# A change to a kernel

A Trainium2 kernel in raw Bass for eight cores. Each change is traced through the code before it is run; then its result is given, and at the end why.

## The inputs

The reference program's inputs, by name, type and shape, before any split over the cores:

~~~text
x: float32 [32, 64, 256]
ctx_2048: float32 [32, 64, 256]
L0_xattn_gamma: float32 [64]
L0_xattn_beta: float32 [64]
L0_xattn_Wq: float32 [512, 64]
L0_xattn_bq: float32 [512]
L0_xattn_Wkv: float32 [1024, 64]
L0_xattn_bkv: float32 [1024]
L0_xattn_Wo: float32 [64, 512]
L0_xattn_bo: float32 [64]
L1_xattn_ln1_w: float32 [256]
L1_xattn_ln1_b: float32 [256]
L1_xattn_ln2_w: float32 [256]
L1_xattn_ln2_b: float32 [256]
L1_xattn_maa_x: float32 [256]
L1_xattn_maa_w: float32 [256]
L1_xattn_maa_k: float32 [256]
L1_xattn_maa_v: float32 [256]
L1_xattn_maa_r: float32 [256]
L1_xattn_maa_g: float32 [256]
L1_xattn_maa_w1: float32 [256, 160]
L1_xattn_maa_w2: float32 [5, 32, 256]
L1_xattn_time_decay: float32 [256]
L1_xattn_decay_w1: float32 [256, 64]
L1_xattn_decay_w2: float32 [64, 256]
L1_xattn_faaaa: float32 [32, 8, 1]
L1_xattn_Wr: float32 [256, 256]
L1_xattn_Wk: float32 [256, 256]
L1_xattn_Wv: float32 [256, 256]
L1_xattn_Wg: float32 [256, 256]
L1_xattn_Wo: float32 [256, 256]
L1_xattn_gn_w: float32 [256]
L1_xattn_gn_b: float32 [256]
L1_xattn_fmaa_k: float32 [256]
L1_xattn_fmaa_r: float32 [256]
L1_xattn_fWk: float32 [256, 256]
L1_xattn_fWr: float32 [256, 256]
L1_xattn_fWv: float32 [256, 256]
~~~

## The kernel

This version passes the check below. Parts that the changes do not touch are left out, as marked.

~~~python
import numpy as np
import concourse.bass as bass
from concourse import mybir
from concourse.alu_op_type import AluOpType as ALU
from contextlib import ExitStack
from typing import Callable, NamedTuple
FP32 = mybir.dt.float32
FR = mybir.dt.float32r
BF16 = mybir.dt.bfloat16
ACT = mybir.ActivationFunctionType
CORES = 8
B_ALL, L, C = 32, 64, 256
B = B_ALL // CORES
P = 128
PAIRS = B // 2
CC = 64
HP = 4
H = 2 * HP
QT = C // P
UNITS = B * HP
T = B * L
TT = T // P
CT = C // P
HS = 8
MAA = 5
MD = 32
DD = 64
EPS = 1e-5
VECTORS = ["ln1_w", "ln1_b", "ln2_w", "ln2_b", "maa_x", "maa_w", "maa_k", "maa_v", "maa_r", "maa_g",
           "time_decay", "faaaa", "gn_w", "gn_b", "fmaa_k", "fmaa_r"]
SQUARES = ["Wr", "Wk", "Wv", "Wg", "Wo", "fWk", "fWr", "fWv"]
FIELDS0 = [("block", P), ("gamma", 1), ("beta", 1), ("wq", HP * CC), ("wk", HP * CC), ("bq", 2 * HP),
           ("wv", HP * CC), ("wo", HP * CC), ("bv", HP), ("bo", 1), ("ident", P)]
FIELDS = [*[(n, CT) for n in VECTORS],
# ... lines 35 to 37 left out
def offsets(fields):
    at, out = 0, {}
    for name, width in fields:
        out[name] = (at, width)
        at += width
    return out, at
OFF, WIDTH = offsets(FIELDS)
OFF0, WIDTH0 = offsets(FIELDS0)
PARTS0 = [0, OFF0["wq"][0], OFF0["wv"][0], WIDTH0]
def build(nc, dram):
    with ExitStack() as es:
        def sb(name, shape, dtype=FP32):
            return es.enter_context(nc.sbuf_tensor(name, shape, dtype))
        def sem(name):
            return es.enter_context(nc.semaphore(name))
# ... lines 53 to 55 left out
        with nc.Block() as program:
            @program.sync
            def _(sp):
                for layer in (first, second):
                    layer.sync(sp)
            @program.gpsimd
            def _(pool):
                for layer in (first, second):
                    layer.gpsimd(pool)
            @program.vector
            def _(dve):
                for layer in (first, second):
                    layer.vector(dve)
            @program.scalar
            def _(act):
                for layer in (first, second):
                    layer.scalar(act)
            @program.tensor
            def _(pe):
                for layer in (first, second):
                    layer.tensor(pe)
# ... lines 77 to 82 left out
class Shared:
    def __init__(self, nc, es, sb, sem):
        self.psum = es.enter_context(nc.psum_tensor("psum", [P, 8 * 512], FP32))
# ... lines 86 to 93 left out
        self.norm1 = Norm(sb, sem, "time")
# ... lines 95 to 104 left out
    def decay(self, c):
        return by_sample(self.banks[4 + c][:, T:2 * T])
    def par(self, name, *dims):
        at, width = OFF[name]
        v = self.params[:, at:at + width]
        return v.rearrange("p (a b) -> p a b", a=dims[0]) if dims else v
    def keep_clock(self, nc, bank, n):
        for _ in range(n):
            nc.tensor.matmul(bank[:, :], self.idle[:, 0:P], self.idle[:, :], start=True, stop=True)
class Norm:
# ... lines 115 to 119 left out
        self.xa = sb("xa_" + name, [P, CT, B, L + 1])
# ... lines 121 to 130 left out
    def moments(self, nc, dve, X, j):
        nc.vector.bn_stats(self.stat[:, j, :], X[:, j, :]).then_inc(self.stats_done, 1)
        dve.wait_ge(self.stats_done, j + 1)
        nc.vector.bn_aggr(self.mom[:, j, :], self.stat[:, j, :]).then_inc(self.moments_done, 1)
    def inverse_std(self, nc, act, eps, j):
        act.wait_ge(self.moments_done, j + 1)
        nc.scalar.activation(self.rstd[:, j:j + 1], self.mom[:, j, 1:2], ACT.Ln, bias=eps[:, 0:1])\
            .then_inc(self.log_done, 1)
        act.wait_ge(self.log_done, j + 1)
        nc.scalar.activation(self.rstd[:, j:j + 1], self.rstd[:, j:j + 1], ACT.Exp, scale=-0.5)\
            .then_inc(self.rstd_done, 1)
    def normalise(self, nc, dve, X, j):
        dve.wait_ge(self.rstd_done, j + 1)
        nc.vector.tensor_scalar(self.xh[:, j, :], X[:, j, :], self.mom[:, j, 0:1], self.rstd[:, j:j + 1],
                                ALU.subtract, ALU.mult).then_inc(self.normalised, 1)
    def turn(self, nc, pe, banks, ident, tokens):
        for j in tokens:
            pe.wait_ge(self.normalised, j + 1)
            for c in range(CT):
                ins = nc.tensor.transpose(banks[c][:, j * P:(j + 1) * P], self.xh[:, j, c * P:(c + 1) * P],
                                          ident[:, :])
                if j == tokens[-1]:
                    ins.then_inc(self.turned, 1)
    def tokens_before(self, c, tokens):
        return by_sample(self.sx[:, c, :])[:, tokens, :], self.xa[:, c, tokens, 0:L], self.xa[:, c, tokens, 1:L + 1]
    def affine(self, nc, act, banks, weight, bias, samples, done=0):
        for c in range(CT):
            act.wait_ge(self.turned, done + c + 1)
            nc.scalar.activation(self.xa[:, c, samples, 1:L + 1], by_sample(banks[c][:, 0:T])[:, samples, :],
                                 ACT.Identity, scale=weight[:, c:c + 1], bias=bias[:, c:c + 1])\
                .then_inc(self.affine_done, 1)
    def diff(self, nc, dve, c, samples, done=0):
        dve.wait_ge(self.affine_done, done + CT)
        dve.wait_ge(self.state_in, 1)
        difference, before, token = self.tokens_before(c, samples)
        nc.vector.tensor_tensor(difference, before, token, ALU.subtract).then_inc(self.diff_done, 1)
def by_sample(t):
    return t.rearrange("p (b l) -> p b l", l=L)
PAIR_SAMPLES = [slice(0, 2), slice(2, 4)]
def low_differences(nc, dve, shared, pair):
    for c in range(CT):
        shared.norm1.diff(nc, dve, c, PAIR_SAMPLES[pair], CT * pair)
def low_sums(nc, dve, shared, pair):
    N1 = shared.norm1
    samples, done = PAIR_SAMPLES[pair], CT * pair
    for c in range(CT):
        dve.wait_ge(N1.diff_done, done + c + 1)
        difference, _, token = N1.tokens_before(c, samples)
        nc.vector.scalar_tensor_tensor(by_sample(shared.xx[:, c, :])[:, samples, :], difference,
                                       shared.par("maa_x")[:, c:c + 1], token, ALU.mult, ALU.add)\
            .then_inc(shared.low_input, 1)
def low_products(nc, pe, shared, pair, low_banks):
    maa_w1 = shared.par("maa_w1", CT)
    for bank, cols in zip(low_banks, (slice(0, P), slice(P, P + MD))):
        for ci in range(CT):
            pe.wait_ge(shared.low_input, CT * pair + ci + 1)
            ins = nc.tensor.matmul(bank, maa_w1[:, ci, cols], shared.xx[:, ci, pair * P:(pair + 1) * P],
                                   start=ci == 0, stop=ci == CT - 1)
        ins.then_inc(shared.low_product, 1)
def attention(nc, sb, sem, shared, dram):
    banks, X, ident, norm1 = shared.banks, shared.X, shared.ident, shared.norm1
    p0 = sb("params0_sb", [P, WIDTH0])
    def par0(name, *dims):
        at, width = OFF0[name]
        t = p0[:, at:at + width]
        return t.rearrange("p (a b) -> p a b", a=dims[0]) if dims else t
    wq, wk, wv, wo = (par0(n, HP, CC) for n in ("wq", "wk", "wv", "wo"))
    bq, bv, block = par0("bq", HP, 2), par0("bv"), par0("block")
    SCALE = CC ** -0.5
    HALF = [slice(0, CC), slice(CC, P)]
    HALF_PAIRS = [(h, copy) for h in range(2) for copy in range(2)]
# ... lines 202 to 217 left out
    PROBS = 2
# ... lines 219 to 231 left out
    def scores(g, h):
        return banks[2 * (g % 2) + h]
    def both_scores(g):
        first = shared.psum[:, 4 * (g % 2) * C:4 * (g % 2 + 1) * C]
        return first.rearrange("p (a n) -> p a n", n=C)
    def by_head(bank):
        return bank[:, :].rearrange("p (h c) -> p h c", h=H)
    def blocks(bank):
        return bank[:, :].rearrange("p (b q) -> p b q", q=CC)
    def row_half(g, r):
        return pT[:, g % 2, :, :, :].rearrange("p h k (a r q) -> p (h k a) r q", a=QT, r=2)[:, :, r, :]
# ... lines 243 to 270 left out
    recip_ready = sem("recip_ready")
    norm_ready = sem("norm_ready")
# ... lines 273 to 285 left out
    IN_SLOT = {1: ("z", 1), 3: ("qq", 4), 4: ("qq", 5), 5: ("z", 2), 6: ("qq", 6), 7: ("qq", 7), 9: ("z", 3),
               12: ("ln", 0)}
    RESIDUALS = {5: 0, 9: 1}
    def product_banks(kind, n):
        if kind == "qq" and n in (1, 2, 3):
            return (banks[2], banks[3]) if n == 1 else (spare, banks[6])
        return turned
    def sync(sp):
        sp.dma_start(X[:, :, :], dram["x_dram"].rearrange("(a s) l n -> (s l) a n", s=2)).then_inc(loaded_x, 16)
        for half in range(2):
            sp.dma_start(cd[HALF[half], :, :], dram["ctx_dram"].rearrange("b l n -> l b n"))\
                .then_inc(loaded_cd[half], 16)
        last = slice(*PARTS0[2:4])
        sp.dma_start(p0[:, last], dram["params0_dram"][:, last]).then_inc(loaded0[2], 16)
        for loaded in (loaded0[1], *loaded_cd, loaded0[2]):
            sp.wait_ge(loaded, 16)
        sp.dma_start(shared.shift[:, :, :, :], dram["shift_dram"]).then_inc(loaded_shift, 16)
        sp.dma_start(shared.state[:, :, :, :], dram["state_dram"]).then_inc(loaded_state, 16)
        sp.dma_start(shared.params[:, :], dram["params_dram"]).then_inc(loaded_params, 16)
    def gpsimd(pool):
        pool.wait_ge(loaded0[2], 16)
        nc.gpsimd.tensor_copy(ident[:, :], par0("ident")).then_inc(ident_copied, 1)
        def normalise(g, h):
            s = g % 2
            pool.wait_ge(recip_ready, 2 * g + h + 1)
            for q in range(QT):
                n = 2 * h + q
                if g == UNITS - 1 and n == 2 * QT - 1:
                    break
                row = probs[:, g % PROBS, h, q, :]
                nc.gpsimd.tensor_scalar(row, row, recip[:, s, n:n + 1], 1.0, ALU.mult, ALU.mult)\
                    .then_inc(norm_ready, 1)
        for g in range(UNITS):
            for h in range(2):
                normalise(g, h)
            if g == UNITS // 2 + 1:
                pool.wait_ge(loaded_shift, 16)
                nc.gpsimd.tensor_copy(norm1.xa[:, :, :, 0], shared.shift[:, 1, :, :]).then_inc(norm1.state_in, 1)
                nc.gpsimd.tensor_copy(shared.norm2.xa[:, :, :, 0], shared.shift[:, 0, :, :])\
                    .then_inc(shared.norm2.state_in, 1)
                pool.wait_ge(loaded_params, 16)
                at = OFF["gn_w"][0]
                nc.gpsimd.tensor_scalar(shared.gn_half.rearrange("p a c -> p (a c)"),
                                        shared.params[:, at:at + 2 * CT], 0.5, 0.0, ALU.mult, ALU.add)\
                    .then_inc(shared.constants_ready, 1)
    def vector(dve):
# ... lines 332 to 345 left out
        dve.wait_ge(gn_offsets, 2)
        nc.vector.tensor_tensor(spread[:, :], spread[:, :], var, ALU.add).then_inc(gn_offsets, 1)
        dve.wait_ge(gn_rstd, 1)
        nc.vector.tensor_scalar(gn_scale[:, :], rstd[:, :], par0("gamma"), None, ALU.mult).then_inc(gn_affine, 1)
        dve.wait_ge(gn_affine, 1)
        nc.vector.tensor_tensor(shift_neg[:, :], gn_scale[:, :], block_mean, ALU.mult).then_inc(gn_affine, 1)
# ... lines 352 to 355 left out
        for p in range(PAIRS):
            nc.vector.tensor_scalar(xn[:, p, :], X[:, p, :], gn_scale[:, p:p + 1], gn_shift[:, p:p + 1],
                                    ALU.mult, ALU.add).then_inc(xn_ready, 1)
        dve.wait_ge(bias_folded, 1)
        for h in range(2):
# ... lines 361 to 363 left out
        def row_max(g):
            dve.wait_ge(scores_ready, g + 1)
            nc.vector.tensor_reduce(neg_max[:, g % 2, :], both_scores(g), mybir.AxisListType.X, ALU.max, negate=True)\
                .then_inc(max_ready, 1)
        def invert_sums(g, h):
            s, cols = g % 2, slice(2 * h, 2 * h + 2)
            dve.wait_ge(probs_ready, 4 * g + 2 * h + 2)
            nc.vector.reciprocal(recip[:, s, cols], sums[:, s, cols]).then_inc(recip_ready, 1)
        def take(kind, n):
            bank = product_banks(kind, n)
            if kind == "qq":
                p, v = divmod(n, HP)
                dve.wait_ge(qq_full, n + 1)
                nc.vector.tensor_scalar(qq[:, 2 * p + 1, v, :], bank[1][:, 0:C], qq_bias[:, v:v + 1], None, ALU.add)\
                    .then_inc(qq_by_dve, 1)
            elif kind == "ln":
                dve.wait_ge(norm1.turned, CT)
                nc.vector.tensor_scalar(norm1.xa[:, 1, PAIR_SAMPLES[0], 1:L + 1], by_sample(bank[1][:, 0:P]),
                                        shared.par("ln1_w")[:, 1:2], shared.par("ln1_b")[:, 1:2], ALU.mult, ALU.add)\
                    .then_inc(norm1.affine_done, 1)
            else:
                dve.wait_ge(z_full, n + 1)
                nc.vector.tensor_copy(z[:, n, 1, :, :], by_head(bank[1])).then_inc(z_by_dve, 1)
        def take_pT(g):
            dve.wait_ge(turned_ready, g + 1)
            if g > 1:
                dve.wait_ge(attended, g - 1)
            nc.vector.tensor_copy(row_half(g, 1), blocks(turned[1])).then_inc(pT_by_dve, 1)
        def add_residual(m, part):
            i, s = divmod(m, 2)
            rows = HALF[s]
            if part == 0:
                dve.wait_ge(attended, HP * (m + 1))
                nc.vector.scalar_tensor_tensor(X[rows, i, :], acc[s][0:CC], out_bias[rows, 0:1], X[rows, i, :],
                                               ALU.add, ALU.add).then_inc(first_added, 1)
            else:
                dve.wait_ge(first_added, m + 1)
                nc.vector.tensor_tensor(X[rows, i, :], acc[s][CC:P], X[rows, i, :], ALU.add)\
                    .then_inc(residual_added, 1)
# ... lines 403 to 407 left out
        dve.wait_ge(bias_out_summed, 1)
        nc.vector.tensor_tensor(out_bias[:, :], par0("bo"), bias_out, ALU.add).then_inc(out_bias_ready, 1)
        invert_sums(0, 0)
        take("z", 0)
        invert_sums(0, 1)
        take("qq", 3)
        for g in range(UNITS):
# ... lines 415 to 431 left out
            if g == UNITS // 2:
                dve.wait_ge(loaded_state, 16)
                nc.vector.tensor_reduce(shared.state_sum[:, :, :], shared.state.rearrange("p c t b -> p c b t"),
                                        mybir.AxisListType.X, ALU.add).then_inc(shared.state_centred, 1)
                dve.wait_ge(shared.state_centred, 1)
                for c in range(CT):
# ... lines 438 to 450 left out
        last = probs[:, (UNITS - 1) % PROBS, 1, QT - 1, :]
        nc.vector.tensor_scalar(last, last, recip[:, (UNITS - 1) % 2, n:n + 1], None, ALU.mult).then_inc(last_norm, 1)
        take_pT(UNITS - 1)
        for part in range(2):
# ... lines 455 to 476 left out
        def exps(g, h):
            s = g % 2
            act.wait_ge(max_ready, g + 1)
            if g >= PROBS:
                act.wait_ge(turned_ready, g - PROBS + 1)
            for q in range(QT):
                n = 2 * h + q
                nc.scalar.activation(probs[:, g % PROBS, h, q, :], scores(g, h)[:, q * C:(q + 1) * C], ACT.Exp,
                                     bias=neg_max[:, s, n:n + 1], accum_out=sums[:, s, n:n + 1])\
                    .then_inc(probs_ready, 1)
        def take(kind, n):
            bank = product_banks(kind, n)
            if kind == "qq":
                p, v = divmod(n, HP)
                act.wait_ge(qq_full, n + 1)
                nc.scalar.activation(qq[:, 2 * p, v, :], bank[0][:, 0:C], ACT.Identity, bias=qq_bias[:, v:v + 1])\
                    .then_inc(qq_by_act, 1)
            elif kind == "ln":
                act.wait_ge(norm1.turned, CT)
                nc.scalar.activation(norm1.xa[:, 0, PAIR_SAMPLES[0], 1:L + 1], by_sample(bank[0][:, 0:P]),
                                     ACT.Identity, scale=shared.par("ln1_w")[:, 0:1],
                                     bias=shared.par("ln1_b")[:, 0:1]).then_inc(norm1.affine_done, 1)
            else:
                act.wait_ge(z_full, n + 1)
                nc.scalar.copy(z[:, n, 0, :, :], by_head(bank[0])).then_inc(z_by_act, 1)
        def take_pT(g):
            act.wait_ge(turned_ready, g + 1)
            if g > 1:
                act.wait_ge(attended, g - 1)
            nc.scalar.copy(row_half(g, 0), blocks(turned[0])).then_inc(pT_by_act, 1)
# ... lines 507 to 532 left out
    def tensor(pe):
# ... lines 534 to 536 left out
        pe.wait_ge(stats_done, 2 * PAIRS)
        nc.tensor.matmul(block_mean, block, moments[:, :, 0], start=True, stop=True).then_inc(gn_means, 1)
        shared.keep_clock(nc, turned[1], 2)
        pe.wait_ge(gn_offsets, 3)
        nc.tensor.matmul(block_var, block, spread[:, :], start=True, stop=True).then_inc(gn_vars, 1)
        shared.keep_clock(nc, turned[1], 2)
        pe.wait_ge(loaded0[1], 16)
# ... lines 544 to 553 left out
        def wait_taken(kind, n):
            if kind == "ln":
                pe.wait_ge(norm1.affine_done, CT)
            else:
                pe.wait_ge(qq_by_act if kind == "qq" else z_by_act, n + 1)
                pe.wait_ge(qq_by_dve if kind == "qq" else z_by_dve, n + 1)
        def product(kind, n):
            bank = product_banks(kind, n)
            if kind == "qq":
                p, v = divmod(n, HP)
                pe.wait_ge(xn_ready, p + 1)
                if n == 0:
                    pe.wait_ge(wqk_ready, 2)
                for s in range(2):
                    ins = nc.tensor.matmul(bank[s][:, 0:C], wqk[HALF[s], v, :, :], xn[HALF[s], p, :],
                                           start=True, stop=True)
                ins.then_inc(qq_full, 1)
            elif kind == "ln":
                norm1.turn(nc, pe, bank, ident, [0])
            else:
                if n == 0:
                    for loaded in loaded_cd:
                        pe.wait_ge(loaded, 16)
                for k in range(QT):
                    ins = nc.tensor.matmul(bank[k][:, :], cd[HALF[k], n, k * P:(k + 1) * P], wz[HALF[k], :, :, :],
                                           start=True, stop=True)
                ins.then_inc(z_full, 1)
# ... lines 581 to 677 left out
        attend(UNITS - 1)
    return Layer(sync, gpsimd, vector, scalar, tensor)
def low_banks_of(shared, pair):
    first, second = ((2, 3), (7, 6))[pair]
    return shared.banks[first][:, 0:P], shared.banks[second][0:MD, T:T + P]
def rwkv(nc, sb, sem, shared, dram):
    par, banks, X, ident = shared.par, shared.banks, shared.X, shared.ident
    N1, N2, a = shared.norm1, shared.norm2, shared.a
    ones8, mean8, centre8 = par("ones8"), par("mean8"), par("centre8")
    spread, gather = par("spread", HS), par("gather", 2)
    maa_w1, maa_w2, maa_w2g = par("maa_w1", CT), par("maa_w2"), par("maa_w2g")
    decay_w1, decay_w2 = par("decay_w1", CT), par("decay_w2")
    W = {n: par(n, CT) for n in SQUARES}
    vec = {n: par(n) for n in VECTORS}
    low1 = sb("low1", [P, T])
    low2 = sb("low2", [MD, T])
    xj = [sb(f"xj{j}", [P, CT, T]) for j in range(MAA)]
    dh = sb("dh", [DD, T])
    we = sb("we", [P, CT, T])
    r, k, v1, g, uk, own, yd, sq, rstd = (
        sb(n, [P, CT, T]) for n in ("r", "k", "v1", "g", "uk", "own", "yd", "sq", "group_rstd"))
    RING = 8
    GROUP = 4
    LAG = 3
    VRING = 2
    s = sb("s", [P, RING, T])
    rs = sb("rs", [P, RING, T])
    spread_copy = sb("spread_copy", [P, 2, T])
    fk, fr = (sb(n, [P, CT, T]) for n in ("fk", "fr"))
    kk = sb("kk", [P, TT, CT * P])
    rr = sb("rr", [P, TT, C])
    names = ["low_tanh", "mix_product", "g_mix_product", "mix_difference", "w_mixed", "k_mixed", "v_mixed",
             "r_mixed", "g_mixed",
             "decay_low", "decay_tanh", "decay_product", "decay_rate", "decay_ready", "k_product", "k_taken",
             "v_product", "v_taken", "r_product", "r_taken", "ruk_ready", "ruk_summed",
             "own_ready", "gate_product", "gate_tanh", "gate_ready", "v_spread", "kv_by_dve", "kv_by_pool", "spread_copied", "state_ready",
             "rs_by_pool", "rs_by_dve", "rs_summed", "squared", "group_var", "group_log", "group_rstd",
             "scaled", "gated", "output_product", "residual_added", "affine_by_dve",
             "key_input", "receptance_input", "key_product",
             "key_relu", "key_squared", "receptance_product", "receptance_tanh", "value_product", "value_gated",
             "output_ready", "stored"]
    S = {n: sem("l1_" + n) for n in names}
    decay_low = banks[6][0:DD, 0:T]
    bank = [bank[:, 0:T] for bank in banks]
    y = [bank[0], bank[1]]
    turn1 = [bank[4], bank[5]]
    turn2 = [[bank[0], bank[1]], [bank[7], bank[6]]]
    g_mix_bank = [bank[0], bank[1]]
    PAIR_TOKENS = [slice(0, P), slice(P, T)]
    k_bank, v_bank, decay_bank, r_bank = [bank[7], bank[7]], [bank[4], bank[5]], [bank[5], bank[6]], [bank[6], bank[7]]
    ruk_bank, gate_bank = [bank[7], bank[7]], [bank[6], bank[4]]
    v_banks = [bank[2], bank[3]]
    var_bank = [banks[7][:, 0:T], banks[7][:, T:T + P], banks[5][:, 0:P]]
    TOKENS = [slice(0, P), slice(P, T)]
    PARTS = [(0, slice(0, T)), (1, TOKENS[0]), (1, TOKENS[1])]
    output_bank = [bank[2], bank[3]]
    key_bank, receptance_bank = [bank[4], bank[5]], [bank[0], bank[1]]
    VALUES = [(0, slice(0, C), bank[2]), (1, slice(0, P), bank[3][:, 0:P]), (1, slice(P, C), bank[4][:, 0:P])]
    MIX = ("w", "k", "v", "r", "g")
    SRC = {"w": 0, "k": 1, "v": 2, "r": 3, "g": 4}
    BY_PAIR = ("w", "v", "k")
    DIFFERENCES = [*[(name, c, pair) for pair in range(PAIRS) for name in BY_PAIR for c in range(CT)],
                   *[(name, c, None) for name in ("r", "g") for c in range(CT)]]
    def mix_bank(name, c, pair):
        if name == "g":
            return g_mix_bank[c]
        tokens = slice(0, T) if pair is None else PAIR_TOKENS[pair]
        return banks[SRC[name]][:, c * T:(c + 1) * T][:, tokens]
    def difference_count(name, pair, c=CT - 1):
        return DIFFERENCES.index((name, c, pair)) + 1
    STEPS = [(c, t) for c in range(CT) for t in range(HS)]
    NS = len(STEPS)
    RS_BY_DVE = (NS - 1,)
    KV_BY_POOL = (3, 6, 9, 12)
    SPREADS = [0, 1, 3, 2, 4, 6, 5, 7, 9, 8, 10, 12, 11, 13, 14, 15]
    def spread_bank(n):
        return v_banks[SPREADS.index(n) % VRING]
    def kv_before(n):
        return sum(1 for m in range(n + 1) if m not in KV_BY_POOL)
    def wait_spread_taken(engine, n):
        if n in KV_BY_POOL:
            engine.wait_ge(S["spread_copied"], KV_BY_POOL.index(n) + 1)
        else:
            engine.wait_ge(S["kv_by_dve"], kv_before(n))
    def count(step, group):
        return sum(1 for n in range(step + 1) if (n in RS_BY_DVE) == group)
    def groups_before(n):
        return (n - RING) // GROUP + 1
    def wait_rs(engine, n):
        by_dve = n in RS_BY_DVE
        engine.wait_ge(S["rs_by_dve" if by_dve else "rs_by_pool"], count(n, by_dve))
    def tiles_by_sample(t):
        return t.rearrange("p c (b l) -> p c b l", b=B)
    def sync(sp):
        for b in range(TT):
            sp.wait_ge(S["output_ready"], sum(1 for piece in VALUES if piece[0] <= b))
            sp.dma_start(dram["out_dram"][b], X[:, b, :]).then_inc(S["stored"], 16)
        sp.wait_ge(S["stored"], 16 * TT)
    def gpsimd(pool):
        for c in range(CT):
            pool.wait_ge(S["mix_difference"], difference_count("r", None, c))
            x = by_sample(xj[SRC["r"]][:, c, :])
            nc.gpsimd.tensor_tensor(x, x, N1.xa[:, c, :, 1:L + 1], ALU.add).then_inc(S["r_mixed"], 1)
        def products_with_k(n):
            c = STEPS[n][0]
            at = KV_BY_POOL.index(n)
            pool.wait_ge(S["spread_copied"], at + 1)
            pool.wait_ge(S["k_taken"], c + 1)
            nc.gpsimd.tensor_tensor(a[:, n, :, 1:L], by_sample(spread_copy[:, at % 2, :])[:, :, 0:L - 1],
                                    by_sample(k[:, c, :])[:, :, 0:L - 1], ALU.mult).then_inc(S["kv_by_pool"], 1)
        def add_token_g(c):
            pool.wait_ge(S["mix_difference"], difference_count("g", None, c))
            x = by_sample(xj[SRC["g"]][:, c, :])
            nc.gpsimd.tensor_tensor(x, x, N1.xa[:, c, :, 1:L + 1], ALU.add).then_inc(S["g_mixed"], 1)
        for n, (c, t) in enumerate(STEPS):
            if n + 2 in KV_BY_POOL:
                products_with_k(n + 2)
            if n in (5, 6):
                add_token_g(n - 5)
            if n in RS_BY_DVE:
                continue
            pool.wait_ge(S["state_ready"], n + 1)
            if n == 0 or t == 0:
                pool.wait_ge(S["r_taken"], c + 1)
            if n >= RING:
                pool.wait_ge(S["rs_summed"], GROUP * groups_before(n))
            nc.gpsimd.tensor_tensor(rs[:, n % RING, :], r[:, c, :], s[:, n % RING, :], ALU.mult)\
                .then_inc(S["rs_by_pool"], 1)
    def vector(dve):
        def mixed(dst, N, weight, c, done, samples):
            nc.vector.scalar_tensor_tensor(by_sample(dst[:, c, :])[:, samples, :],
                                           by_sample(N.sx[:, c, :])[:, samples, :],
                                           vec[weight][:, c:c + 1], N.xa[:, c, samples, 1:L + 1],
                                           ALU.mult, ALU.add).then_inc(done, 1)
        dve.wait_ge(shared.constants_ready, 1)
        dve.wait_ge(shared.state_centred, 1 + CT)
        def add_token(name, pair):
            dve.wait_ge(S["mix_difference"], difference_count(name, pair))
            tokens, samples = (slice(0, T), slice(0, B)) if pair is None else (PAIR_TOKENS[pair], PAIR_SAMPLES[pair])
            x = xj[SRC[name]][:, :, tokens].rearrange("p c (b l) -> p c b l", l=L)
            nc.vector.tensor_tensor(x, x, N1.xa[:, :, samples, 1:L + 1], ALU.add).then_inc(S[name + "_mixed"], 1)
        def mix_difference(name, c, pair):
            tokens = slice(0, T) if pair is None else PAIR_TOKENS[pair]
            if name == "g":
                dve.wait_ge(S["g_mix_product"], c + 1)
            else:
                dve.wait_ge(S["mix_product"], PAIRS if pair is None else pair + 1)
            nc.vector.scalar_tensor_tensor(xj[SRC[name]][:, c, tokens], mix_bank(name, c, pair),
                                           vec["maa_" + name][:, c:c + 1], N1.sx[:, c, tokens],
                                           ALU.add, ALU.mult).then_inc(S["mix_difference"], 1)
        for c in range(CT):
            mix_difference("w", c, 0)
        N1.normalise(nc, dve, X, 1)
        add_token("w", 0)
        mix_difference("v", 0, 0)
        dve.wait_ge(N1.turned, CT + 1)
        nc.vector.tensor_scalar(N1.xa[:, 0, PAIR_SAMPLES[1], 1:L + 1], by_sample(turn1[0][:, P:T]),
                                vec["ln1_w"][:, 0:1], vec["ln1_b"][:, 0:1], ALU.mult, ALU.add)\
            .then_inc(N1.affine_done, 1)
        low_differences(nc, dve, shared, 1)
        low_sums(nc, dve, shared, 1)
        mix_difference("v", 1, 0)
        for c in range(CT):
            mix_difference("k", c, 0)
        add_token("v", 0)
        add_token("k", 0)
        for name in BY_PAIR:
            for c in range(CT):
                mix_difference(name, c, 1)
            add_token(name, 1)
        def take_k():
            dve.wait_ge(S["k_product"], 1)
            nc.vector.tensor_copy(k[:, 0, :], k_bank[0]).then_inc(S["k_taken"], 1)
        def ruk(c):
            dve.wait_ge(S["r_taken"], c + 1)
            nc.vector.scalar_tensor_tensor(uk[:, c, :], k[:, c, :], vec["faaaa"][:, c:c + 1], r[:, c, :],
                                           ALU.mult, ALU.mult).then_inc(S["ruk_ready"], 1)
        def own_part(c):
            dve.wait_ge(S["ruk_summed"], c + 1)
            dve.wait_ge(S["v_taken"], c + 1)
            nc.vector.tensor_tensor(own[:, c, :], ruk_bank[c], v1[:, c, :], ALU.mult).then_inc(S["own_ready"], 1)
        def gate(c):
            dve.wait_ge(S["gate_tanh"], c + 1)
            nc.vector.scalar_tensor_tensor(g[:, c, :], g[:, c, :], 1.0, gate_bank[c], ALU.add, ALU.mult)\
                .then_inc(S["gate_ready"], 1)
        def products_with_r(n):
            c = STEPS[n][0]
            dve.wait_ge(S["state_ready"], n + 1)
            if n >= RING:
                dve.wait_ge(S["rs_summed"], GROUP * groups_before(n))
            nc.vector.tensor_tensor(rs[:, n % RING, :], r[:, c, :], s[:, n % RING, :], ALU.mult)\
                .then_inc(S["rs_by_dve"], 1)
        def step(n):
            c, t = STEPS[n]
            if t == 0:
                dve.wait_ge(S["k_taken"], c + 1)
            if n in KV_BY_POOL:
                dve.wait_ge(S["kv_by_pool"], KV_BY_POOL.index(n) + 1)
            else:
                dve.wait_ge(S["v_spread"], SPREADS.index(n) + 1)
                nc.vector.tensor_tensor(a[:, n, :, 1:L], by_sample(spread_bank(n))[:, :, 0:L - 1],
                                        by_sample(k[:, c, :])[:, :, 0:L - 1], ALU.mult).then_inc(S["kv_by_dve"], 1)
                dve.wait_ge(S["kv_by_dve"], kv_before(n))
            if t == 0:
                dve.wait_ge(S["decay_ready"], c + 1)
            if n >= RING:
                wait_rs(dve, n - RING)
            factors = shared.decay(c)
            nc.vector.tensor_tensor_scan(s[:, n % RING, :], factors.rearrange("p b l -> p (b l)"),
                                         a[:, n, :, :].rearrange("p b l -> p (b l)"), 0.0,
                                         ALU.mult, ALU.add).then_inc(S["state_ready"], 1)
        def group_norm(n, part):
            c, tokens = PARTS[n]
            if part == 0:
                dve.wait_ge(S["group_rstd"], n + 1)
                nc.vector.scalar_tensor_tensor(yd[:, c, tokens], y[c][:, tokens], shared.gn_half[:, 0, c:c + 1],
                                               rstd[:, c, tokens], ALU.mult, ALU.mult).then_inc(S["scaled"], 1)
            if part == 1:
                dve.wait_ge(S["scaled"], n + 1)
                dve.wait_ge(S["gate_ready"], c + 1)
                nc.vector.scalar_tensor_tensor(yd[:, c, tokens], yd[:, c, tokens], shared.gn_half[:, 1, c:c + 1],
                                               g[:, c, tokens], ALU.add, ALU.mult).then_inc(S["gated"], 1)
        for c in range(CT):
            mix_difference("r", c, None)
        take_k()
        BETWEEN = {1: [lambda: mix_difference("g", 0, None)], 2: [lambda: mix_difference("g", 1, None)],
                   3: [lambda: ruk(0)], 7: [lambda: ruk(1)], 9: [lambda: own_part(0)], 13: [lambda: own_part(1)]}
        for n in range(NS):
            step(n)
            if n in RS_BY_DVE:
                products_with_r(n)
            for between in BETWEEN.get(n, ()):
                between()
        for c in range(CT):
            gate(c)
        for n in range(len(PARTS)):
            for part in range(2):
                group_norm(n, part)
        def residual(b):
            dve.wait_ge(S["output_product"], b + 1)
            nc.vector.tensor_tensor(X[:, b, :], output_bank[b], X[:, b, :], ALU.add)\
                .then_inc(S["residual_added"], 1)
        residual(0)
# ... lines 921 to 930 left out
        def difference(b):
            dve.wait_ge(N2.affine_done, 1 if b == 0 else 1 + CT)
            if b == 0:
                dve.wait_ge(S["affine_by_dve"], 1)
                dve.wait_ge(N2.state_in, 1)
            samples = PAIR_SAMPLES[b]
            nc.vector.tensor_tensor(tiles_by_sample(N2.sx[:, :, :])[:, :, samples, :],
                                    N2.xa[:, :, samples, 0:L], N2.xa[:, :, samples, 1:L + 1],
                                    ALU.subtract).then_inc(N2.diff_done, 1)
        def mixes_of(b):
            dve.wait_ge(N2.diff_done, b + 1)
            for dst, weight, done in ((fk, "fmaa_k", S["key_input"]), (fr, "fmaa_r", S["receptance_input"])):
                for c in range(CT):
                    mixed(dst, N2, weight, c, done, PAIR_SAMPLES[b])
# ... lines 945 to 952 left out
        def gate_value(n):
            b, cols, bank_cols = VALUES[n]
            dve.wait_ge(S["value_product"], n + 1)
            dve.wait_ge(S["receptance_tanh"], b + 1)
            nc.vector.scalar_tensor_tensor(rr[:, b, cols], rr[:, b, cols], 1.0, bank_cols, ALU.add, ALU.mult)\
                .then_inc(S["value_gated"], 1)
        def add_value(n):
            b, cols, _ = VALUES[n]
            dve.wait_ge(S["value_gated"], n + 1)
            nc.vector.scalar_tensor_tensor(X[:, b, cols], rr[:, b, cols], 0.5, X[:, b, cols], ALU.mult, ALU.add)\
                .then_inc(S["output_ready"], 1)
        gate_value(0)
# ... lines 965 to 967 left out
                part(n)
    def scalar(act):
        def low_tanh(pair):
            for n, (low, bank) in enumerate(zip((low1, low2), low_banks_of(shared, pair))):
                act.wait_ge(shared.low_product, 2 * pair + n + 1)
                nc.scalar.activation(low[:, pair * P:(pair + 1) * P], bank, ACT.Tanh).then_inc(S["low_tanh"], 1)
        low_tanh(0)
        act.preload_act_table_set("natural_log_exp_and_others")
        N1.inverse_std(nc, act, shared.eps, 1)
        act.wait_ge(N1.turned, 2 * CT)
        nc.scalar.activation(N1.xa[:, 1, PAIR_SAMPLES[1], 1:L + 1], by_sample(turn1[1][:, P:T]), ACT.Identity,
                             scale=vec["ln1_w"][:, 1:2], bias=vec["ln1_b"][:, 1:2]).then_inc(N1.affine_done, 1)
        act.preload_act_table(ACT.Tanh)
        low_tanh(1)
        act.wait_ge(S["decay_low"], PAIRS)
        nc.scalar.activation(dh[:, :], decay_low, ACT.Tanh).then_inc(S["decay_tanh"], 1)
        def take(name, c):
            to, bank = {"k": (k, k_bank), "r": (r, r_bank), "v": (v1, v_bank)}[name]
            act.wait_ge(S[name + "_product"], c + 1)
            nc.scalar.copy(to[:, c, :], bank[c]).then_inc(S[name + "_taken"], 1)
        def decay(c):
            act.wait_ge(S["decay_product"], c + 1)
            nc.scalar.activation(we[:, c, :], decay_bank[c], ACT.Exp, bias=vec["time_decay"][:, c:c + 1])\
                .then_inc(S["decay_rate"], 1)
            act.wait_ge(S["decay_rate"], c + 1)
            if c == 0:
                act.wait_ge(shared.decay_zeroed, CT)
            nc.scalar.activation(shared.decay(c)[:, :, 1:L], by_sample(we[:, c, :])[:, :, 0:L - 1], ACT.Exp, scale=-1.0)\
                .then_inc(S["decay_ready"], 1)
        def copy_spread(n):
            at = KV_BY_POOL.index(n)
            act.wait_ge(S["v_spread"], SPREADS.index(n) + 1)
            if at >= 2:
                act.wait_ge(S["kv_by_pool"], at - 1)
            nc.scalar.copy(spread_copy[:, at % 2, :], spread_bank(n)).then_inc(S["spread_copied"], 1)
        def gate_tanh(c):
            act.wait_ge(S["gate_product"], c + 1)
            nc.scalar.activation(g[:, c, :], gate_bank[c], ACT.Tanh, scale=0.5).then_inc(S["gate_tanh"], 1)
        take("v", 0)
        decay(0)
# ... lines 1008 to 1018 left out
        def square(n):
            c, tokens = PARTS[n]
            act.wait_ge(S["rs_summed"], (c + 1) * HS)
            nc.scalar.activation(sq[:, c, tokens], y[c][:, tokens], ACT.Square).then_inc(S["squared"], 1)
        def group_rstd(n):
            c, tokens = PARTS[n]
            act.wait_ge(S["group_var"], n + 1)
            nc.scalar.activation(rstd[:, c, tokens], var_bank[n], ACT.Ln, bias=shared.eps[:, 0:1])\
                .then_inc(S["group_log"], 1)
            act.wait_ge(S["group_log"], n + 1)
            nc.scalar.activation(rstd[:, c, tokens], rstd[:, c, tokens], ACT.Exp, scale=-0.5)\
                .then_inc(S["group_rstd"], 1)
# ... lines 1031 to 1037 left out
        def affine(b, c):
            act.wait_ge(N2.turned, CT * b + c + 1)
            nc.scalar.activation(N2.xa[:, c, PAIR_SAMPLES[b], 1:L + 1],
                                 by_sample(turn2[b][c][:, b * P:(b + 1) * P]), ACT.Identity,
                                 scale=vec["ln2_w"][:, c:c + 1], bias=vec["ln2_b"][:, c:c + 1])\
                .then_inc(N2.affine_done, 1)
# ... lines 1044 to 1056 left out
    def tensor(pe):
        def product(bank, w, src, cols):
            for ci in range(CT):
                ins = nc.tensor.matmul(bank, w[:, ci, cols], src[:, ci, :], start=ci == 0, stop=ci == CT - 1)
            return ins
        def tile(c):
            return slice(c * P, (c + 1) * P)
        def mix(pair):
            pe.wait_ge(S["low_tanh"], 2 if pair == 0 else 3)
            if pair > 0:
                pe.wait_ge(S["mix_difference"], difference_count("k", pair - 1))
            for c in range(CT):
                for name in MIX[:4]:
                    j = SRC[name]
                    rows = slice(j * MD, (j + 1) * MD)
                    ins = nc.tensor.matmul(mix_bank(name, c, pair), maa_w2[rows, tile(c)],
                                           low1[rows, PAIR_TOKENS[pair]], start=True, stop=True)
            ins.then_inc(S["mix_product"], 1)
        def mix_g():
            pe.wait_ge(S["low_tanh"], 2 * PAIRS)
            pe.wait_ge(S["mix_difference"], difference_count("k", 1))
            for c in range(CT):
                nc.tensor.matmul(g_mix_bank[c], maa_w2g[0:MD, tile(c)], low2[:, :], start=True, stop=True)\
                    .then_inc(S["g_mix_product"], 1)
        def project_low_decay(pair):
            pe.wait_ge(S["w_mixed"], pair + 1)
            if pair == 1:
                pe.wait_ge(S["low_tanh"], 2 * PAIRS)
            tokens = PAIR_TOKENS[pair]
            for ci in range(CT):
                ins = nc.tensor.matmul(decay_low[:, tokens], decay_w1[:, ci, :], xj[SRC["w"]][:, ci, tokens],
                                       start=ci == 0, stop=ci == CT - 1)
            ins.then_inc(S["decay_low"], 1)
        def project_first(name, pair):
            pe.wait_ge(S[name + "_mixed"], pair + 1)
            pe.wait_ge(N1.affine_done, 2 * CT)
            pe.wait_ge(S["low_tanh"], 2 * PAIRS - 1)
            to, tokens = {"k": k_bank, "v": v_bank}[name][0], PAIR_TOKENS[pair]
            for ci in range(CT):
                ins = nc.tensor.matmul(to[:, tokens], W["W" + name][:, ci, tile(0)], xj[SRC[name]][:, ci, tokens],
                                       start=ci == 0, stop=ci == CT - 1)
            if pair == 1:
                ins.then_inc(S[name + "_product"], 1)
        def project(name, c):
            if (name, c) == ("r", 0):
                pe.wait_ge(S["r_mixed"], CT)
            if (name, c) == ("k", 1):
                pe.wait_ge(S["k_taken"], 1)
            if (name, c) == ("v", 1):
                pe.wait_ge(S["decay_rate"], 1)
            if (name, c) == ("r", 1):
                pe.wait_ge(S["k_taken"], 2)
            to = {"k": k_bank, "v": v_bank, "r": r_bank}[name][c]
            product(to, W["W" + name], xj[SRC[name]], tile(c)).then_inc(S[name + "_product"], 1)
        def project_decay(c):
            if c == 0:
                pe.wait_ge(S["decay_tanh"], 1)
            else:
                pe.wait_ge(S["r_taken"], 1)
            nc.tensor.matmul(decay_bank[c], decay_w2[0:DD, tile(c)], dh[:, :], start=True, stop=True)\
                .then_inc(S["decay_product"], 1)
        def sum_ruk(c):
            pe.wait_ge(S["ruk_ready"], c + 1)
            pe.wait_ge(S["r_taken"], CT)
            if c == 1:
                pe.wait_ge(S["own_ready"], 1)
            nc.tensor.matmul(ruk_bank[c], ones8, uk[:, c, :], start=True, stop=True).then_inc(S["ruk_summed"], 1)
        def project_gate(c):
            if c == 0:
                pe.wait_ge(S["g_mixed"], CT)
                pe.wait_ge(S["decay_rate"], 2)
            else:
                pe.wait_ge(S["state_ready"], HS)
            product(gate_bank[c], W["Wg"], xj[SRC["g"]], tile(c)).then_inc(S["gate_product"], 1)
        def spread_v(at):
            n = SPREADS[at]
            c, t = STEPS[n]
            if at == 0:
                pe.wait_ge(S["mix_difference"], difference_count("k", 1))
            if at == 1:
                pe.wait_ge(S["mix_difference"], difference_count("r", None))
            if at >= VRING:
                wait_spread_taken(pe, SPREADS[at - VRING])
            pe.wait_ge(S["v_taken"], c + 1)
            nc.tensor.matmul(spread_bank(n), spread[:, t, :], v1[:, c, :], start=True, stop=True)\
                .then_inc(S["v_spread"], 1)
        def sum_rs(group):
            for n in range(GROUP * group, GROUP * (group + 1)):
                wait_rs(pe, n)
            if group == 0:
                pe.wait_ge(S["mix_difference"], difference_count("g", None))
            for n in range(GROUP * group, GROUP * (group + 1)):
                c, t = STEPS[n]
                rows = slice(32 * (t % GROUP), 32 * (t % GROUP + 1))
                nc.tensor.matmul(y[c][rows], gather[:, t // GROUP, :], rs[:, n % RING, :],
                                 start=t < GROUP, stop=t >= GROUP, skip_group_check=True)\
                    .then_inc(S["rs_summed"], 1)
        def add_own(c):
            pe.wait_ge(S["own_ready"], c + 1)
            nc.tensor.matmul(y[c], centre8, own[:, c, :], start=False, stop=False, skip_group_check=True)
        def variance(n):
            c, tokens = PARTS[n]
            pe.wait_ge(S["squared"], n + 1)
            if n == 0:
                pe.wait_ge(S["own_ready"], 2)
            elif n == 1:
                pe.wait_ge(S["group_log"], 1)
            else:
                pe.wait_ge(S["state_ready"], NS)
            nc.tensor.matmul(var_bank[n], mean8, sq[:, c, tokens], start=True, stop=True).then_inc(S["group_var"], 1)
        mix(0)
        pe.wait_ge(shared.decay_zeroed, CT)
        shared.keep_clock(nc, banks[5], 9)
        N1.turn(nc, pe, turn1, ident, [1])
        project_low_decay(0)
        low_products(nc, pe, shared, 1, low_banks_of(shared, 1))
        mix(1)
        project_first("v", 0)
        project_first("k", 0)
        project_low_decay(1)
        project_first("v", 1)
        project_decay(0)
        project_first("k", 1)
        for n in range(VRING):
            spread_v(n)
        mix_g()
        project("r", 0)
        BETWEEN = {0: [lambda: project("k", 1)], 2: [lambda: project("v", 1)], 3: [lambda: project_decay(1)],
                   4: [lambda: project("r", 1)], 7: [lambda: sum_ruk(0)], 9: [lambda: project_gate(0)],
                   10: [lambda: add_own(0)], 11: [lambda: sum_ruk(1)], 12: [lambda: project_gate(1)]}
        for n in range(NS):
            if n + VRING < NS:
                spread_v(n + VRING)
            for between in BETWEEN.get(n, ()):
                between()
            if n >= LAG and (n - LAG) % GROUP == GROUP - 1:
                sum_rs((n - LAG) // GROUP)
        variance(0)
        add_own(1)
        sum_rs(NS // GROUP - 1)
        variance(1)
        variance(2)
        pe.wait_ge(S["gated"], 1)
        for b in range(TT):
            nc.tensor.matmul(output_bank[b], yd[:, 0, TOKENS[b]], W["Wo"][:, 0, :], start=True, stop=False)
        for b in range(TT):
            pe.wait_ge(S["gated"], b + 2)
            nc.tensor.matmul(output_bank[b], yd[:, 1, TOKENS[b]], W["Wo"][:, 1, :], start=False, stop=True)\
                .then_inc(S["output_product"], 1)
        shared.keep_clock(nc, banks[4], 8)
# ... lines 1207 to 1209 left out
        def key(b):
            for c in range(CT):
                for ci in range(CT):
                    if c == 0:
                        pe.wait_ge(S["key_input"], CT * b + ci + 1)
                    ins = nc.tensor.matmul(key_bank[b][:, tile(c)], W["fWk"][:, ci, tile(c)],
                                           fk[:, ci, b * P:(b + 1) * P], start=ci == 0, stop=ci == CT - 1)
            ins.then_inc(S["key_product"], 1)
        def receptance(b):
            pe.wait_ge(S["receptance_input"], CT * (b + 1))
            for ci in range(CT):
                ins = nc.tensor.matmul(receptance_bank[b], fr[:, ci, b * P:(b + 1) * P], W["fWr"][:, ci, :],
                                       start=ci == 0, stop=ci == CT - 1)
            ins.then_inc(S["receptance_product"], 1)
        def value(b, cols, bank_cols):
            pe.wait_ge(S["key_squared"], b + 1)
            for ci in range(CT):
                ins = nc.tensor.matmul(bank_cols, kk[:, b, tile(ci)], W["fWv"][:, ci, cols],
                                       start=ci == 0, stop=ci == CT - 1)
            ins.then_inc(S["value_product"], 1)
# ... lines 1230 to 1235 left out
def row_order():
    p = np.arange(P)
    head, at = p % 16, 4 * (p % 32 // 16) + p // 32
    return head * HS + at
# ... lines 1240 to 1252 left out
def constants0():
    p = np.arange(P)
    block = (p[:, None] // CC == p[None, :] // CC).astype(np.float32) / np.float32(CC)
    return {"block": block, "ident": np.eye(P, dtype=np.float32)}
def tiles(a):
    return a.reshape(-1, P, a.shape[1]).transpose(1, 0, 2).reshape(P, -1)
def pack0(inputs):
    def l0(name):
        return np.asarray(inputs["L0_xattn_" + name])
    def twice(a):
        return np.concatenate([a, a], 0)
    def by_head(w):
        pairs = w.reshape(HP, 2, CC, -1)
        full = np.zeros((HP, 2, CC, 2, w.shape[1]), w.dtype)
        for h in range(2):
            full[:, h, :, h] = pairs[:, h]
        return tiles(full.reshape(HP * P, -1))
# ... lines 1270 to 1276 left out
    def l1(name):
        return np.asarray(inputs["L1_xattn_" + name])
    def padded(a):
        full = np.zeros((P, a.shape[1]), a.dtype)
        full[:a.shape[0]] = a
        return full
# ... lines 1283 to 1294 left out
def kernel(**inputs):
# ... lines 1296 to 1300 left out
    def arrays(core):
        mine = slice(core * B, (core + 1) * B)
        ctx = np.ascontiguousarray(context[mine])
        shift = np.ascontiguousarray(ctx[:, 0:2].reshape(B, 2, CT, P).transpose(3, 1, 2, 0))
        state = np.ascontiguousarray(ctx[:, 2:2 + HS].reshape(B, CT, P, HS).transpose(2, 1, 3, 0))
        return {"x_dram": np.ascontiguousarray(x[mine]), "ctx_dram": ctx, "params_dram": params,
                "params0_dram": params0, "shift_dram": shift, "state_dram": state}
    in_maps = [arrays(core) for core in range(CORES)]
    nc = bacc.Bacc("TRN2", target_bir_lowering=False, num_devices=CORES)
    dram = {n: nc.dram_tensor(n, v.shape, FP32, kind="ExternalInput").ap() for n, v in in_maps[0].items()}
    dram["out_dram"] = nc.dram_tensor("out_dram", (PAIRS, P, C), FP32, kind="ExternalOutput").ap()
# ... lines 1312 to 1315 left out
~~~

## The check

Each version is built for the chip and then run in the instruction-level simulator with its race detector on. The run must end, and the outputs must be finite and agree with the reference within bounds. A version can fail by a data race, a semaphore race, a deadlock, NaN or inf, wrong values, a read of memory that it has not written, or a refusal by the build. The simulator fills memory that was never written with NaN and refuses most reads of bytes that still belong to an earlier tile.

## Change 1, to the kernel above

~~~diff
--- before.py
+++ after.py
@@ -692,7 +692,7 @@
     low1 = sb("low1", [P, T])
     low2 = sb("low2", [MD, T])
     xj = [sb(f"xj{j}", [P, CT, T]) for j in range(MAA)]
-    dh = sb("dh", [DD, T])
+    dh = sb("dh", [P, T])
     we = sb("we", [P, CT, T])
     r, k, v1, g, uk, own, yd, sq, rstd = (
         sb(n, [P, CT, T]) for n in ("r", "k", "v1", "g", "uk", "own", "yd", "sq", "group_rstd"))
@@ -708,7 +708,7 @@
     rr = sb("rr", [P, TT, C])
     names = ["low_tanh", "mix_product", "g_mix_product", "mix_difference", "w_mixed", "k_mixed", "v_mixed",
              "r_mixed", "g_mixed",
-             "decay_low", "decay_tanh", "decay_product", "decay_rate", "decay_ready", "k_product", "k_taken",
+             "decay_low", "hidden_padded", "decay_tanh", "decay_product", "decay_rate", "decay_ready", "k_product", "k_taken",
              "v_product", "v_taken", "r_product", "r_taken", "ruk_ready", "ruk_summed",
              "own_ready", "gate_product", "gate_tanh", "gate_ready", "v_spread", "kv_by_dve", "kv_by_pool", "spread_copied", "state_ready",
              "rs_by_pool", "rs_by_dve", "rs_summed", "squared", "group_var", "group_log", "group_rstd",
@@ -774,10 +774,9 @@
             sp.dma_start(dram["out_dram"][b], X[:, b, :]).then_inc(S["stored"], 16)
         sp.wait_ge(S["stored"], 16 * TT)
     def gpsimd(pool):
-        for c in range(CT):
-            pool.wait_ge(S["mix_difference"], difference_count("r", None, c))
-            x = by_sample(xj[SRC["r"]][:, c, :])
-            nc.gpsimd.tensor_tensor(x, x, N1.xa[:, c, :, 1:L + 1], ALU.add).then_inc(S["r_mixed"], 1)
+        pool.wait_ge(S["mix_difference"], difference_count("r", None, 0))
+        x = by_sample(xj[SRC["r"]][:, 0, :])
+        nc.gpsimd.tensor_tensor(x, x, N1.xa[:, 0, :, 1:L + 1], ALU.add).then_inc(S["r_mixed"], 1)
         def products_with_k(n):
             c = STEPS[n][0]
             at = KV_BY_POOL.index(n)
@@ -792,8 +791,8 @@
         for n, (c, t) in enumerate(STEPS):
             if n + 2 in KV_BY_POOL:
                 products_with_k(n + 2)
-            if n in (5, 6):
-                add_token_g(n - 5)
+            if n in (7, 8):
+                add_token_g(n - 7)
             if n in RS_BY_DVE:
                 continue
             pool.wait_ge(S["state_ready"], n + 1)
@@ -841,6 +840,7 @@
             mix_difference("k", c, 0)
         add_token("v", 0)
         add_token("k", 0)
+        nc.vector.memset(dh[DD:P, :], 0.0).then_inc(S["hidden_padded"], 1)
         for name in BY_PAIR:
             for c in range(CT):
                 mix_difference(name, c, 1)
@@ -899,9 +899,12 @@
                                                g[:, c, tokens], ALU.add, ALU.mult).then_inc(S["gated"], 1)
         for c in range(CT):
             mix_difference("r", c, None)
+        dve.wait_ge(S["mix_difference"], difference_count("r", None))
+        x = by_sample(xj[SRC["r"]][:, 1, :])
+        nc.vector.tensor_tensor(x, x, N1.xa[:, 1, :, 1:L + 1], ALU.add).then_inc(S["r_mixed"], 1)
         take_k()
-        BETWEEN = {1: [lambda: mix_difference("g", 0, None)], 2: [lambda: mix_difference("g", 1, None)],
-                   3: [lambda: ruk(0)], 7: [lambda: ruk(1)], 9: [lambda: own_part(0)], 13: [lambda: own_part(1)]}
+        BETWEEN = {2: [lambda: ruk(0)], 4: [lambda: mix_difference("g", 0, None)], 5: [lambda: mix_difference("g", 1, None)],
+                   7: [lambda: ruk(1)], 9: [lambda: own_part(0)], 12: [lambda: own_part(1)]}
         for n in range(NS):
             step(n)
             if n in RS_BY_DVE:
@@ -980,7 +983,7 @@
         act.preload_act_table(ACT.Tanh)
         low_tanh(1)
         act.wait_ge(S["decay_low"], PAIRS)
-        nc.scalar.activation(dh[:, :], decay_low, ACT.Tanh).then_inc(S["decay_tanh"], 1)
+        nc.scalar.activation(dh[0:DD, :], decay_low, ACT.Tanh).then_inc(S["decay_tanh"], 1)
         def take(name, c):
             to, bank = {"k": (k, k_bank), "r": (r, r_bank), "v": (v1, v_bank)}[name]
             act.wait_ge(S[name + "_product"], c + 1)
@@ -1110,10 +1113,11 @@
             product(to, W["W" + name], xj[SRC[name]], tile(c)).then_inc(S[name + "_product"], 1)
         def project_decay(c):
             if c == 0:
+                pe.wait_ge(S["hidden_padded"], 1)
                 pe.wait_ge(S["decay_tanh"], 1)
             else:
                 pe.wait_ge(S["r_taken"], 1)
-            nc.tensor.matmul(decay_bank[c], decay_w2[0:DD, tile(c)], dh[:, :], start=True, stop=True)\
+            nc.tensor.matmul(decay_bank[c], decay_w2[:, tile(c)], dh[:, :], start=True, stop=True)\
                 .then_inc(S["decay_product"], 1)
         def sum_ruk(c):
             pe.wait_ge(S["ruk_ready"], c + 1)
@@ -1179,11 +1183,11 @@
         project_first("k", 1)
         for n in range(VRING):
             spread_v(n)
-        mix_g()
         project("r", 0)
-        BETWEEN = {0: [lambda: project("k", 1)], 2: [lambda: project("v", 1)], 3: [lambda: project_decay(1)],
-                   4: [lambda: project("r", 1)], 7: [lambda: sum_ruk(0)], 9: [lambda: project_gate(0)],
-                   10: [lambda: add_own(0)], 11: [lambda: sum_ruk(1)], 12: [lambda: project_gate(1)]}
+        BETWEEN = {1: [lambda: project("k", 1)], 2: [lambda: mix_g()], 3: [lambda: project("v", 1)],
+                   4: [lambda: project_decay(1)], 5: [lambda: project("r", 1)], 7: [lambda: sum_ruk(0)],
+                   9: [lambda: sum_ruk(1)], 10: [lambda: add_own(0)], 12: [lambda: project_gate(0)],
+                   13: [lambda: project_gate(1)]}
         for n in range(NS):
             if n + VRING < NS:
                 spread_v(n + VRING)
~~~

### Trace

1. Hunks in order.
- `dh` goes from `[DD, T]` to `[P, T]`.
- A semaphore `hidden_padded` is added.
- GpSimd keeps only chunk 0 of the r addition. `add_token_g(0)` and `add_token_g(1)` move from n = 5, 6 to 7, 8.
- VectorE gains a memset of `dh[DD:P, :]`.
- VectorE gains the r addition of chunk 1, before `take_k()`. Its `BETWEEN` becomes: ruk(0) at 2, g differences at 4 and 5, ruk(1) at 7, own_part(0) at 9, own_part(1) at 12.
- ScalarE writes `dh[0:DD, :]`.
- TensorE's decay product reads 128 rows of `decay_w2` and `dh`, with a new wait.
- `mix_g()` (banks 0, 1) moves from before `project("r", 0)` to n = 2. k1 moves to 1, v1 to 3, decay1 to 4, r1 to 5, sum_ruk(1) to 9, gate0 to 12, gate1 to 13.

2. Are all rows of `dh` written before the matmul? Rows 0–63 come from the Tanh, and rows 64–127 from `nc.vector.memset(dh[DD:P, :], 0.0)`. TensorE waits `hidden_padded >= 1` and `decay_tanh >= 1`, each met by a single increment. The two writes are disjoint. The memset stands ahead of the pair 1 differences and waits for nothing from `project_decay`. In SBUF the bytes per partition do not change. Both operands now have 128 rows and the output is still 256 columns in one bank, so the shapes are legal.

3. What do `decay_w2` rows 64–127 hold? `shared.params` is loaded whole from `params_dram`, so the bytes are written. The packing line is left out; a helper `padded` fills rows past the array with zeros. Finite values there meet zero rows of `dh`, so the sum is unchanged.

4. The r addition. `DIFFERENCES` has 2·3·2 = 12 pair entries, then r0 = 13, r1 = 14, g0 = 15, g1 = 16. GpSimd waits 13 and touches chunk 0. VectorE waits `difference_count("r", None)` = 14 and touches chunk 1, so its own preceding write is complete. `N1.xa` is complete: `low_differences(..., 1)` waited `affine_done >= 4` earlier on VectorE. `project("r", 0)` waits `r_mixed >= 2`; exactly two increments exist, so both must land. The split is ordered.

5. Did `project("r", 0)` lose a cover when `mix_g` left its front? It writes bank 6, previously read by ScalarE for `low2` and for `decay_low`. `project_low_decay(1)` waited `low_tanh >= 4`, and `project_decay(0)` waited `decay_tanh >= 1`, both earlier on TensorE. The other lost wait, difference 12, stands in `spread_v(0)`. This closes.

6. `mix_g` at n = 2 writes banks 0 and 1. It still waits `low_tanh >= 4` and difference 12, after which the w and k mixes are read. The next writer of these banks is `sum_rs(0)`, at n = 6 because (6−3)%4 = 3. It waits difference 16, reached on VectorE after step 5. Step 5 needs `v_spread >= 7`, issued at TensorE n = 4, and no `rs_summed`. There is neither a cycle nor an overlap in the bank.

7. The g data. GpSimd at n = 7, 8 waits 15 and 16, produced after steps 4 and 5. GpSimd n = 7 first runs `products_with_k(9)`, needing `spread_copied >= 3`; spread 9 is index 8, issued at TensorE n = 6, after `v_taken >= 2`. v1 is now projected at n = 3, earlier than that. `project_gate(0)` at n = 12 waits `g_mixed >= 2`.

8. ruk and own. ruk(0) after step 2 needs `r_taken >= 1`; project r0 is before TensorE's loop, and k0 was waited for in step 0. ruk(1) after step 7 needs `r_taken >= 2`, and project r1 waits `k_taken >= 2`, so k1 is covered. `sum_ruk(0)` at n = 7 waits `r_taken >= 2` before it overwrites bank 7. `sum_ruk(1)` at n = 9 waits `ruk_ready >= 2` and `own_ready >= 1`, the latter after step 9. Step 9 needs products from spread 9 and `rs_by_pool >= 2`, nothing after TensorE n = 9. Then own_part(1) after step 12 waits `ruk_summed >= 2`. Bank 7 stays alternated by waits.

9. Banks 4, 5 and 6. The decay factors lie in the upper halves of banks 4 and 5. v1 (bank 5) waits `decay_rate >= 1`. Step 8's scan waits `decay_ready >= 2` and follows `v_taken >= 2` through its spread, so ScalarE no longer reads bank 5 for v1. Gate1 (bank 4) waits `state_ready >= 8`, past the last scan of chunk 0. Gate0 (bank 6) waits `decay_rate >= 2`. PSUM is guarded per bank, as the Trainium skill's PSUM page asks.

10. Can TensorE's order cross ScalarE's order? ScalarE's order of takes, copies and gate tanhs after `decay(0)` is left out. Of the pairs of a product that ScalarE consumes and a spread that waits for a copy, two changed their relative order on TensorE.
- `spread_v(7)` at n = 5 waits `spread_copied >= 2`, and project r1 now comes after it; before, r1 was at n = 4. If ScalarE took r1 before `copy_spread(6)`, the two would lock.
- `spread_v(13)` at n = 11 waits `spread_copied >= 4`, and gate0 now comes after it, at n = 12. A `gate_tanh(0)` ahead of `copy_spread(12)` would lock.
In the old order spread 6 was issued at n = 3, ahead of r1 at 4, and spread 12 at n = 9 just ahead of gate0. A ScalarE queue following issue order has the copies first, which is safe. The printed lines show no cycle.

11. The same test for the other moves. k1 at n = 1 is still ahead of `spread_v(4)`, which waits for copy 3. v1 at 3 and decay1 at 4 are ahead of `spread_v(7)`. `spread_v(4)` at n = 2 stood ahead of v1 before as well, so `copy_spread(3)` must already precede the take of v1. These close on any ScalarE order under which the old code ran.

12. Tail. `add_own(0)` at n = 10 waits `own_ready >= 1` and precedes `sum_rs(1)` in the same trip, as before. `variance(0)` waits `own_ready >= 2`, met after step 12. Gate1 at 13 is issued before the tail, and VectorE's `gate(c)` runs after its loop, so no wait points backwards.

13. Weighing. Values, semaphore totals and bank uses agree. The riskiest new access is the 128-row read of `dh`, closed by `pe.wait_ge(S["hidden_padded"], 1)` together with `decay_tanh`. The remaining risk is a deadlock through the unseen ScalarE order of step 10. The forecast is a pass.

Verdict before the run: it passes the check (chance of passing: 76 in 100).

### Result

The version passed the check. It also gave the right result on a Trainium2 chip.

## Why change 1 passed

A near version failed with a data race:

~~~text
RaceCondition: Serialization hazard (Pool instruction with Q7 core 4 writing SBUF partitions 64-79 then Pool instruction with Q7 core 0 writing SBUF partitions 64-79): the earlier instruction is Pool instruction #72 and engine Pool is only synchronized with Pool instructions through #65 when the current instruction issues; two Q7 cores both reading, or both writing, the same 16 SBUF partitions at the same time can corrupt data and hang the Pool engine (seen on trn2 hardware). Make the Pool engine wait for the earlier instruction's completion before it issues the current one.
Earlier instruction:
[cut]
~~~

From that version to this one:

~~~diff
--- before.py
+++ after.py
@@ -775,5 +775,4 @@
         sp.wait_ge(S["stored"], 16 * TT)
     def gpsimd(pool):
-        nc.gpsimd.memset(dh[DD:P, :], 0.0).then_inc(S["hidden_padded"], 1)
         pool.wait_ge(S["mix_difference"], difference_count("r", None, 0))
         x = by_sample(xj[SRC["r"]][:, 0, :])
@@ -842,4 +841,5 @@
         add_token("v", 0)
         add_token("k", 0)
+        nc.vector.memset(dh[DD:P, :], 0.0).then_inc(S["hidden_padded"], 1)
         for name in BY_PAIR:
             for c in range(CT):
~~~

The easiest thing to break was the new zero fill of `dh[DD:P, :]`, and specifically which engine runs it. In the near version `nc.gpsimd.memset(dh[DD:P, :], 0.0)` opened the second layer's `gpsimd`, with no wait in front of it. In a Pool compute instruction the Q7 cores are counted from the operand's start partition, so a fill starting at partition 64 gives partitions 64-79 to core 0. The earlier Pool instruction #72 had core 4 writing those same partitions, and Pool was synchronized only through #65. That matches an operand starting at partition 0. Instruction #72 is likely one of the last Pool writes of the attention layer; the message does not name its line.

Here `nc.vector.memset(dh[DD:P, :], 0.0)` does the fill. Every printed Pool operand then starts at partition 0, so each core stays on its own partitions from one instruction to the next. The rule that two such writes by different cores need a completion wait between them comes from the message.

The fill still lands in time: `pe.wait_ge(S["hidden_padded"], 1)` and `pe.wait_ge(S["decay_tanh"], 1)` stand before the 128-row matmul. The moved r addition is held by `difference_count("r", None)` = 14. The moved `mix_g` is followed by `sum_rs(0)`, which waits for difference 16.

The trace in hindsight. The forecast was right. Step 2 decided the fill's order towards TensorE, but it did not ask why the engine mattered: it never looked at the start partition 64 or at the Q7 cores, which is where the near version raced. Steps 4 to 9 closed the moved additions and banks on printed lines.

Step 3 rested on the left-out packing of `decay_w2`, and step 10 on the left-out ScalarE order. The pass settles both as far as needed: the outputs stayed right with 128 rows, and the run ended, so neither `copy_spread(6)` against r1 nor `copy_spread(12)` against `gate_tanh(0)` locks.

To carry over: when a fill or other operation on part of the partitions is added, check its start partition if it would run on Pool: after a full-width Pool instruction, an operand that starts at another partition than 0 has a different Q7 core serve the same 16 partitions, and where both read or both write them, a wait for the earlier instruction's completion or an explicit drain between the two, or another engine with its own semaphore to the reader, keeps it safe.
